# A change to a kernel

A Trainium2 kernel in raw Bass. Each change is traced through the code before it is run; then its result is given, and at the end why.

## The inputs

From the reference program:

~~~python
kernel_name = 'mk_prb_d1_jaxref_r4_e74d09'
~~~

The reference program's inputs, by name, type and shape:

~~~text
L0_attn_x: float32 [4, 2048, 256]
L0_attn_Wq: float32 [256, 256]
L0_attn_bq: float32 [256]
L0_attn_Wk: float32 [256, 256]
L0_attn_bk: float32 [256]
L0_attn_Wv: float32 [256, 256]
L0_attn_bv: float32 [256]
L0_attn_Wo: float32 [256, 256]
L0_attn_bo: float32 [256]
L0_ffn_k0: bool [512, 1024]
L0_ffn_k1: bool [1024, 1024]
L0_ffn_k2: bool [1024, 256]
L0_ffn_s0: float32 []
L0_ffn_s1: float32 []
L0_ffn_s2: float32 []
~~~

## The kernel

This version passes the check below. Parts that the changes do not touch are left out, as marked.

~~~python
from contextlib import ExitStack
import numpy as np
import concourse.bass as bass
from concourse import mybir
ALU = mybir.AluOpType
ACT = mybir.ActivationFunctionType
AX = mybir.AxisListType
F32 = mybir.dt.float32
F32R = mybir.dt.float32r
BF16 = mybir.dt.bfloat16
U8 = mybir.dt.uint8
I32 = mybir.dt.int32
P = 128
B, N, D, H = 4, 2048, 256, 16
DH = D // H
T = B * N
G = B * H
F = 1024
C = 512
NC = T // C
CB = N // C
TT = C // P
DT = D // P
FT = F // P
KT = N // P
PARTS = 2
AUG = 3 * DH
ROWS = AUG + PARTS
EPS = 1e-5
ADDED = 2
SCALE = 1.0 / float(np.sqrt(np.float32(D)))
SAFE = 40.0
THETA = 10000.0
HEADS = 4
PASSES = G // HEADS
STEPS = HEADS * KT
PBUF = 4
BANKS = 3
FFN_FROM = 2
PIECES = 4
SPLIT_AT = 44
SUMS = 2 * FT
FIRST, SECOND, THIRD = range(3)
PROJECT_AT = 6
BURSTS = (2, 1, 2, 2, 1) * 2
ROUNDS = [(KT * j + sum(BURSTS[:n]), BURSTS[n]) for j in range(HEADS) for n in range(len(BURSTS))]
def sums_in(layer):
    return (FT, FT, TT)[layer]
def size_of(layer):
    return (2 * DT, 2 * FT, 2 * FT)[layer]
def spread(total, weights):
    ends = [round(total * sum(weights[:n + 1]) / sum(weights)) for n in range(len(weights))]
    return [e - b for b, e in zip([0] + ends, ends)]
def visits():
    weights = [3, 3, 2] * (BURSTS.count(2) * HEADS)
    counts = [[1, 2] * (FT // 2), [6] * FT, [3] * TT]
    out, at = [], 0
    for layer in (FIRST, SECOND, THIRD):
        for phase, n in enumerate(counts[layer]):
            share = [1, 0][:n] if layer == FIRST else weights[at:at + n]
            part = 0
            for count in spread(size_of(layer), share):
                out.append([(layer, phase, part + m) for m in range(count)])
                part += count
            at += n
    assert len(out) == len(weights)
    return out
def rounds():
    left, out, ends = visits(), [], []
    for at, (first, count) in enumerate(ROUNDS):
        n = 3 if count == 2 else 0
        out.append(left[:n])
        ends.append([(layer, phase) for visit in left[:n] for layer, phase, part in visit if part == size_of(layer) - 1])
        left = left[n:]
    assert not left
    return out, ends
VISITS, ENDS = rounds()
def place(projects, layer, phase):
    if layer == FIRST:
        return phase
    return (FT + 1) * layer + phase + (TT if projects else 0)
PROJECT_PLACE = FT + 1
OUTS = (place(False, THIRD, TT) + 1, place(True, THIRD, TT) + 1)
def swap_number(layer, phase):
    return (FT - 1) * layer + phase
SWAPS = swap_number(THIRD, TT - 1)
def outs_before(i, projects):
    return OUTS[True] * i - CB * TT if projects else OUTS[False] * i
def ahead(b, r, n):
    return (b, r + n) if r + n < CB else (b + 1, r + n - CB)
def exists(last_batch, r, n):
    return not last_batch or r + n < CB
def prepare(nc, a, w, scratch):
    ctx = ExitStack()
    with ctx:
        def sb(name, shape, dt):
            return ctx.enter_context(nc.sbuf_tensor(name, shape, dt))
        def sem(name):
            return ctx.enter_context(nc.semaphore(name))
        x_chunk = sb("x_chunk", [P, 2, TT, D], F32)
        stats = sb("stats", [P, 2, TT, 6], F32)
        mean2 = sb("mean2", [P, 2, TT], F32)
        diff = sb("diff", [P, 2, TT], F32)
        var = sb("var", [P, 2, TT], F32)
        eps = sb("eps", [P, 1], F32)
        minus_one = sb("minus_one", [P, 1], F32)
        std = sb("std", [P, 2, TT], F32)
        rstd = sb("rstd", [P, 2, TT], F32)
        shift_ln = sb("shift_ln", [P, 2, TT], F32)
        xn = sb("xn", [P, 2, TT, D], F32)
        xnT = sb("xnT", [P, 2, DT, C], F32)
        cos = sb("cos", [P, N], F32)
        sin = sb("sin", [P, N], F32)
        wqk = sb("wqk", [P, 2, DT, D], F32)
        wv = sb("wv", [P, DT, D], F32)
        bqk = sb("bqk", [P, 2, DT], F32)
        ident = sb("ident", [P, P], F32)
        per_head_f = sb("per_head_f", [P, 32], F32)
        per_head = sb("per_head", [P, 32], BF16)
        qk = sb("qk", [P, 8, C], F32)
        swapped = sb("swapped", [P, 2, C], F32)
        by_cos = sb("by_cos", [P, 2, C], F32)
        turned = sb("turned", [P, 2, C], F32)
        parts = sb("parts", [P, 2, PARTS, C], F32R)
        square = sb("square", [P, 4, C], BF16)
        norms = sb("norms", [P, C], F32)
        v_sb = sb("v_sb", [P, 2, H, TT, DH], F32)
        k0 = sb("k0", [P, 2 * DT, F], U8)
        k1 = sb("k1", [P, FT, F], U8)
        k2 = sb("k2", [P, FT, D], U8)
        d0 = sb("d0", [P, DT, F], BF16)
        s_in = sb("s_in", [P, 3], F32)
        sign = sb("sign", [P, 3], F32)
        size = sb("size", [P, 3], F32)
        sign2 = sb("sign2", [P, 3], F32)
        sign_n = sb("sign_n", [P, 3], F32)
        scale01 = sb("scale01", [P, 1], F32)
        worst = sb("worst", [P, 1], F32)
        worst_row = sb("worst_row", [1, P], F32)
        prod = sb("prod", [1, P // 2], F32)
        bound2 = sb("bound2", [1, 1], F32)
        bound = sb("bound", [1, 1], F32)
        ones = sb("ones", [1, G], F32)
        fill = sb("fill", [G, N], F32R)
        zero = sb("zero", [G, N], F32R)
        bcol = sb("bcol", [G, 1], F32)
        ps_t = ctx.enter_context(nc.psum_tensor("ps_t", [P, DT, C], F32))
        ps_p = ctx.enter_context(nc.psum_tensor("ps_p", [P, 2, C], F32))
        ps_v = ctx.enter_context(nc.psum_tensor("ps_v", [P, TT, D], F32))
        ps_n = ctx.enter_context(nc.psum_tensor("ps_n", [P, 2, C], F32))
        chunk_loaded = [sem(f"chunk_loaded{u}") for u in range(2)]
        ident_loaded = sem("ident_loaded")
        weights_loaded = sem("weights_loaded")
        tables_loaded = sem("tables_loaded")
        ffn_loaded = sem("ffn_loaded")
        stat_done = sem("stat_done")
        stat_step = sem("stat_step")
        rstd_done = sem("rstd_done")
        var_ready = sem("var_ready")
        std_ready = sem("std_ready")
        ln_ready = sem("ln_ready")
        consts_ready = sem("consts_ready")
        scales_step = sem("scales_step")
        signs_ready = sem("signs_ready")
        d0_ready = sem("d0_ready")
        xn_ready = sem("xn_ready")
        xn_used = sem("xn_used")
        xnT_ready = sem("xnT_ready")
        xnT_stored = [sem(f"xnT_stored{u}") for u in range(2)]
        proj_ready = sem("proj_ready")
        qk_ready = sem("qk_ready")
        square_ready = sem("square_ready")
        v_done = sem("v_done")
        norm_done = sem("norm_done")
        v_ready = sem("v_ready")
        store_begun = sem("store_begun")
        v_stored = [sem(f"v_stored{u}") for u in range(2)]
        swap_begun = sem("swap_begun")
        swap_done = sem("swap_done")
        turn_step = sem("turn_step")
        turn_done = sem("turn_done")
        split_step = sem("split_step")
        parts_ready = sem("parts_ready")
        parts_stored = [sem(f"parts_stored{u}") for u in range(2)]
        norm_used = sem("norm_used")
        bound_step = sem("bound_step")
        worst_ready = sem("worst_ready")
        worst_turned = sem("worst_turned")
        bound2_ready = sem("bound2_ready")
        bound_ready = sem("bound_ready")
        bound_spread = sem("bound_spread")
        fill_ready = sem("fill_ready")
        fill_stored = sem("fill_stored")
        x_c = a["x"].rearrange("b (r t p) d -> b r p t d", p=P, t=TT)
        q_out = scratch["q"].rearrange("a (b m p) (r n) -> b m r p a n", b=B, p=P, n=C)
        k_out = scratch["k"].rearrange("a (b m p) (r n) -> b m r p a n", b=B, p=P, n=C)
        xnT_out = scratch["xnT"].rearrange("c (k p) n -> c p k n", p=P)
        v_out = scratch["v"].rearrange("(b h) p (r t) d -> b r p h (t d)", b=B, r=CB)
        block = ctx.enter_context(nc.Block())
        @block.sync
        def _(sp):
            sp.dma_start(ident[:], a["ident"]).then_inc(ident_loaded, 16)
            for n, name in enumerate(("Wq", "Wk")):
                sp.dma_start(wqk[:, n], a[name].rearrange("(k p) n -> p k n", p=P)).then_inc(weights_loaded, 16)
            for n, name in enumerate(("bq", "bk")):
                sp.dma_start(bqk[:, n], a[name].rearrange("(m p) -> p m", p=P), allow_slow_non_contiguous=True).then_inc(weights_loaded, 16)
            sp.dma_start(per_head_f[:], a["per_head"]).then_inc(weights_loaded, 16)
# ... lines 208 to 222 left out
            with sp.Fori(0, B) as b:
                for r in range(CB):
# ... lines 225 to 227 left out
                    for j in range(4):
# ... lines 229 to 232 left out
                        sp.wait_ge(parts_ready, 16 * b + (4 * r + j + 3))
                        sp.dma_start((q_out if j < DT else k_out)[b, j % DT, r], parts[:, j % 2].bitcast(F32)).then_inc(parts_stored[j % 2], 16)
            sp.wait_ge(fill_ready, 2)
            sp.dma_start(scratch["shift"][0], fill[:].bitcast(F32)).then_inc(fill_stored, 16)
# ... lines 237 to 242 left out
        def _(act):
            for u in range(2):
                act.dma_start(x_chunk[:, u], x_c[0, u]).then_inc(chunk_loaded[u], 16)
            def deviation(n, u):
                act.wait_ge(var_ready, n + 1)
                nc.scalar.activation(std[:, u], var[:, u], ACT.Sqrt, bias=eps[:, 0:1], scale=1.0 / D).then_inc(std_ready, 1)
            def normalise(b, r):
                u = r % 2
                act.wait_ge(ln_ready, 4 * b + (r + 1))
                act.wait_ge(xn_used, 4 * b + (r + 1))
                for t in range(TT):
                    last = nc.scalar.activation(xn[:, u, t], x_chunk[:, u, t], ACT.Identity,
                                                bias=shift_ln[:, u, t:t + 1], scale=rstd[:, u, t:t + 1])
                last.then_inc(xn_ready, 1)
            def load_x(b, r, then):
                u = r % 2
                act.wait_ge(xn_ready, 4 * b + (r + 1))
                act.dma_start(x_chunk[:, u], x_c[then[0], then[1]]).then_inc(chunk_loaded[u], 16)
            def transposed(b, r):
                u = r % 2
                act.wait_ge(xn_used, 4 * b + (r + 3))
                act.wait_ge(xnT_stored[u], 32 * b + 16 * (r // 2 + 1))
                nc.scalar.activation(xnT[:, u].rearrange("p k n -> p (k n)"), ps_t[:].rearrange("p k n -> p (k n)"),
                                     ACT.Copy).then_inc(xnT_ready, 1)
# ... lines 267 to 272 left out
            def batch(b, last_batch):
                for r in range(CB):
                    act.wait_ge(weights_loaded, 16 * 6)
                    for j in range(4):
                        if j == 1 and exists(last_batch, r, 1):
                            deviation(4 * b + (r + 1), 1 - r % 2)
                        if j == 3 and exists(last_batch, r, 1):
                            normalise(*ahead(b, r, 1))
                            if exists(last_batch, r, 3):
# ... lines 282 to 295 left out
                    if last_batch:
                        part = slice(r * FT // CB, (r + 1) * FT // CB)
                        if r < DT:
                            nc.scalar.activation(w["w0"][:, r], d0[:, r], ACT.Copy, scale=sign[:, 0:1])
# ... lines 300 to 313 left out
            def turn(b, r):
                u = r % 2
                pe.wait_ge(xn_ready, 4 * b + (r + 1))
                for t in range(TT):
                    for k in range(DT):
                        last = nc.tensor.transpose(ps_t[:, k, t * P:(t + 1) * P], xn[:, u, t, k * P:(k + 1) * P], ident[:])
                last.then_inc(xn_used, 1)
# ... lines 321 to 378 left out
        def _(dve):
            steps = [0]
            def done(ins, on=None):
                steps[0] += 1
                ins.then_inc(bound_step, 1)
                dve.wait_ge(bound_step, steps[0])
# ... lines 385 to 408 left out
            def factors(bb, rr):
                u, n = rr % 2, 4 * bb + rr
                dve.wait_ge(std_ready, n + 1)
                nc.vector.reciprocal(rstd[:, u], std[:, u]).then_inc(rstd_done, 1)
                dve.wait_ge(rstd_done, n + 1)
                nc.vector.scalar_tensor_tensor(out=shift_ln[:, u], in0=mean2[:, u], scalar=-0.5, in1=rstd[:, u],
                                               op0=ALU.mult, op1=ALU.mult).then_inc(ln_ready, 1)
# ... lines 416 to 419 left out
            def swap(b, n):
                dve.wait_ge(qk_ready, 16 * b + (n + 1))
                dve.wait_ge(turn_done, 16 * b + (n + 7))
                dve.sem_inc(swap_begun, 1)
                nc.vector.stream_shuffle(swapped[:, n % 2], qk[:, n % 8], [i ^ 1 for i in range(32)]).then_inc(swap_done, 1)
            def keep_norms(b, r):
                dve.wait_ge(norm_done, 4 * b + (r + 2))
                dve.wait_ge(norm_used, 4 * b + (r + 2))
                nc.vector.tensor_tensor(norms[:], norms[:], ps_n[:, r % 2], ALU.max).then_inc(norm_used, 1)
            def split(b, n):
                x, p = turned[:, n % 2], parts[:, n % 2]
                if n % 4 == ADDED:
                    dve.wait_ge(turn_done, 16 * b + (n + 8))
                    dve.wait_ge(turn_step, 32 * b + (2 * n + 2))
                    dve.wait_ge(parts_ready, 16 * b + (n + 1))
                    nc.vector.tensor_tensor(x, by_cos[:, n % 2], swapped[:, n % 2], ALU.add).then_inc(turn_done, 1)
                dve.wait_ge(turn_done, 16 * b + (n + 9))
                dve.wait_ge(parts_stored[n % 2], 128 * b + 16 * (n // 2 + 1))
                nc.vector.tensor_copy(p[:, 0], x).then_inc(split_step, 1)
                dve.wait_ge(split_step, 16 * b + (n + 1))
                nc.vector.tensor_tensor(p[:, 1], x, p[:, 0].bitcast(F32), ALU.subtract).then_inc(parts_ready, 1)
            def bound_scores():
                dve.wait_ge(worst_turned, 1)
                done(nc.vector.tensor_copy(worst_row[:], ps_t[0:1, 0, 0:P]))
                done(nc.vector.tensor_tensor(prod[:], worst_row[:, 0:P // 2], worst_row[:, P // 2:P], ALU.mult))
                nc.vector.tensor_reduce(bound2[:], prod[:], AX.X, ALU.max).then_inc(bound2_ready, 1)
                dve.wait_ge(bound2_ready, 1)
                nc.vector.tensor_scalar(w["loose"][:], bound2[:], (SAFE / SCALE) ** 2, 0.0, ALU.is_le, ALU.is_equal).then_inc(fill_ready, 1)
            def spread_bound():
                dve.wait_ge(bound_spread, 1)
                done(nc.vector.tensor_scalar(bcol[:], ps_t[0:G, 1, 0:1], -1.0, None, ALU.mult))
                nc.vector.tensor_scalar(fill[:], zero[:].bitcast(F32), bcol[:, 0:1], None, ALU.add).then_inc(fill_ready, 1)
            def batch(b, last_batch):
                for r in range(CB):
# ... lines 454 to 461 left out
                    if exists(last_batch, r, 2):
                        factors(*ahead(b, r, 2))
                    if not another:
                        keep_norms(b, r)
                        dve.wait_ge(norm_used, NC + 2)
                        nc.vector.tensor_reduce(worst[:], norms[:], AX.X, ALU.max).then_inc(worst_ready, 1)
                        split(b, n + 2)
                        bound_scores()
                    else:
                        split(b, n + 2)
                    if another:
# ... lines 473 to 475 left out
                    if another:
                        swap(b, n + 5)
                    else:
                        spread_bound()
            sums(0, 1)
            swap(0, 0)
            factors(0, 1)
            swap(0, 1)
            dve.wait_ge(ffn_loaded, 16 * 6)
            nc.vector.tensor_tensor(d0[:], k0[:, 0:DT], k0[:, DT:2 * DT], ALU.subtract).then_inc(d0_ready, 1)
            done(nc.vector.tensor_scalar(sign2[:], s_in[:], 0.0, 2.0, ALU.is_ge, ALU.mult))
            done(nc.vector.tensor_scalar(sign[:], sign2[:], -1.0, None, ALU.add))
            done(nc.vector.tensor_tensor(size[:], s_in[:], sign[:], ALU.mult))
            done(nc.vector.tensor_scalar(sign2[:], sign[:], 2.0, None, ALU.mult))
            done(nc.vector.tensor_scalar(scale01[:], size[:, 0:1], size[:, 1:2], 8.0, ALU.mult, ALU.mult))
            done(nc.vector.tensor_tensor(w["scale"][:], scale01[:], s_in[:, 2:3], ALU.mult))
            nc.vector.tensor_scalar(sign_n[:], sign[:], -1.0, None, ALU.mult).then_inc(signs_ready, 1)
            with dve.Fori(0, B - 1) as b:
                batch(b, False)
            batch(B - 1, True)
def maxima(nc, w, scratch):
    ctx = ExitStack()
    with ctx:
        def sb(name, shape, dt):
            return ctx.enter_context(nc.sbuf_tensor(name, shape, dt))
        def sem(name):
            return ctx.enter_context(nc.semaphore(name))
        q_rows = sb("max_q_rows", [AUG, N], F32R)
        k_rows = sb("max_k_rows", [AUG, N], F32R)
        least = sb("least", [P, KT], F32)
        parts = sb("least_parts", [P, PARTS, KT], F32R)
        ps = ctx.enter_context(nc.psum_tensor("ps_max", [P, 2, N], F32))
        rows_loaded = sem("max_rows_loaded")
        scores_ready = sem("max_scores_ready")
        scores_used = sem("max_scores_used")
        split_step = sem("max_split_step")
        shift_ready = sem("max_shift_ready")
        shift_stored = sem("max_shift_stored")
        shift_out = scratch["shift"].rearrange("a g (t p) -> g a p t", p=P)
        block = ctx.enter_context(nc.Block())
        @block.sync
        def _(sp):
            loose = sp.value_load(w["loose"][0:1, 0:1], min_val=0, max_val=1)
            with sp.If(loose > 0):
                with sp.Fori(0, G) as g:
                    sp.wait_ge(scores_ready, KT * g + KT)
                    k_head, q_head = heads_of(scratch)
                    sp.dma_start(k_rows[0:2 * DH, :].bitcast(F32), k_head[g]).then_inc(rows_loaded, 16)
                    sp.dma_start(k_rows[2 * DH:AUG, :].bitcast(F32), k_head[g, 0]).then_inc(rows_loaded, 16)
                    sp.dma_start(q_rows[0:2 * DH, :].bitcast(F32), q_head[g, 0:1].broadcast_to([2, DH, N])).then_inc(rows_loaded, 16)
                    sp.dma_start(q_rows[2 * DH:AUG, :].bitcast(F32), q_head[g, 1]).then_inc(rows_loaded, 16)
                    sp.wait_ge(shift_ready, g + 1)
                    for n in range(PARTS):
                        sp.dma_start(shift_out[g, n], parts[:, n].bitcast(F32), allow_slow_non_contiguous=True).then_inc(shift_stored, 16)
                sp.wait_ge(shift_stored, 16 * PARTS * (G + 1))
        @block.tensor
        def _(pe):
            loose = pe.value_load(w["loose"][0:1, 0:1], min_val=0, max_val=1)
            with pe.If(loose > 0):
                pe.sem_inc(scores_ready, KT)
                with pe.Fori(0, G) as g:
                    pe.wait_ge(rows_loaded, 16 * 4 * g + 16 * 4)
                    for t in range(KT):
                        pe.wait_ge(scores_used, KT * g + (t + 1))
                        for c in range(CB):
                            last = nc.tensor.matmul(ps[:, t % 2, c * C:(c + 1) * C], q_rows[:, t * P:(t + 1) * P],
                                                    k_rows[:, c * C:(c + 1) * C], start=True, stop=True)
                        last.then_inc(scores_ready, 1)
                pe.wait_ge(scores_used, KT * G + 2)
        @block.vector
        def _(dve):
            loose = dve.value_load(w["loose"][0:1, 0:1], min_val=0, max_val=1)
            with dve.If(loose > 0):
                dve.sem_inc(scores_used, 2)
                dve.sem_inc(shift_stored, 16 * PARTS)
                with dve.Fori(0, G) as g:
                    for t in range(KT):
                        dve.wait_ge(scores_ready, KT * g + (KT + t + 1))
                        nc.vector.tensor_reduce(least[:, t:t + 1], ps[:, t % 2], AX.X, ALU.max, negate=True).then_inc(scores_used, 1)
                    dve.wait_ge(scores_used, KT * g + (KT + 2))
                    dve.wait_ge(shift_stored, 16 * PARTS * g + 16 * PARTS)
                    nc.vector.tensor_copy(parts[:, 0], least[:]).then_inc(split_step, 1)
                    dve.wait_ge(split_step, g + 1)
                    nc.vector.tensor_tensor(parts[:, 1], least[:], parts[:, 0].bitcast(F32), ALU.subtract).then_inc(shift_ready, 1)
GROUP_ROWS = P // 2
LOADS = 2 * (2 + 4)
def heads_of(scratch):
    return (scratch[name].rearrange("a (g d) n -> g a d n", d=DH) for name in ("k", "q"))
def load_rows(sp, scratch, g, q_rows, k_rows, loaded):
    k_head, q_head = heads_of(scratch)
    shift = scratch["shift"].rearrange("a g (h w n) -> g w a h n", w=2, n=C)
    q_half = scratch["q"].rearrange("a (g d) (h w n) -> g a w d h n", d=DH, w=2, n=C)
    for w in range(2):
        at = GROUP_ROWS * w
        sp.dma_start(k_rows[at:at + 2 * DH, :].bitcast(F32), k_head[g]).then_inc(loaded, 16)
        sp.dma_start(k_rows[at + 2 * DH:at + AUG, :].bitcast(F32), k_head[g, 0]).then_inc(loaded, 16)
        sp.dma_start(q_rows[at:at + DH].bitcast(F32), q_half[g, 0, w]).then_inc(loaded, 16)
        sp.dma_start(q_rows[at + DH:at + 2 * DH].bitcast(F32), q_half[g, 0, w]).then_inc(loaded, 16)
        sp.dma_start(q_rows[at + 2 * DH:at + AUG].bitcast(F32), q_half[g, 1, w]).then_inc(loaded, 16)
        sp.dma_start(q_rows[at + AUG:at + ROWS].bitcast(F32), shift[g, w]).then_inc(loaded, 16)
def attend(nc, a, w, scratch, out):
    ctx = ExitStack()
    with ctx:
        def sb(name, shape, dt):
            return ctx.enter_context(nc.sbuf_tensor(name, shape, dt))
        def sem(name):
            return ctx.enter_context(nc.semaphore(name))
        k_rows = sb("k_rows", [P, 2, N], F32R)
        q_rows = sb("q_rows", [P, 2, CB // 2, C], F32R)
        v_ones = sb("v_ones", [P, 2, KT, 2 * DH], F32)
        probs = sb("probs", [P, PBUF, N], F32)
        heads = sb("heads", [P, 2, C], F32)
        sums = sb("sums", [P, 2, C], F32)
        xT = sb("xT", [P, DT, C], F32)
        xT_hi = sb("xT_hi", [P, DT, C], F32R)
        xT_lo = sb("xT_lo", [P, DT, C], F32R)
        h1_hi = sb("h1_hi", [P, FT, C], F32R)
        h1_lo = sb("h1_lo", [P, FT, C], F32R)
        h2_hi = sb("h2_hi", [P, FT, C], F32R)
        h2_lo = sb("h2_lo", [P, FT, C], F32R)
        rest = sb("rest_sum", [P, TT, D], F32)
        bo = sb("bo", [P, D], F32)
        wo = sb("wo", [P, DT, D], F32)
        bv = sb("bv", [P, DT], F32)
        headsT = sb("headsT", [P, DT, C], F32)
        y = sb("y", [P, TT, D], F32)
        carry = (xT[:, 0], headsT[:, 0])
        bv_wide = y[:, 0].rearrange("p (k n) -> p k n", k=DT)
        last_headsT = probs[:, :, 0:DT * C].rearrange("p r (k n) -> p r k n", k=DT)
        last_y = probs[:, :, DT * C:DT * C + TT * D].rearrange("p r (t d) -> p r t d", t=TT)
        ps_s = ctx.enter_context(nc.psum_tensor("ps_s", [P, 2, 2, C], F32))
        ps_o = ctx.enter_context(nc.psum_tensor("ps_o", [P, C], F32))
        ps_f = ctx.enter_context(nc.psum_tensor("ps_f", [P, BANKS, C], F32))
        rows_loaded = [sem(f"rows_loaded{u}") for u in range(2)]
        v_loaded = [sem(f"v_loaded{u}") for u in range(2)]
        consts_loaded = sem("out_consts_loaded")
        xT_loaded = sem("xT_loaded")
        x_loaded = sem("x_loaded")
        y_loaded = sem("y_loaded")
        last_loaded = [sem(f"last_loaded{r}") for r in range(CB)]
        bv_spread = sem("bv_spread")
        bias_made = sem("bias_made")
        bias_ready = sem("bias_ready")
        rows_set = sem("rows_set")
        ones_set = sem("ones_set")
        turn_begun = sem("turn_begun")
        scores_ready = sem("scores_ready")
        probs_ready = sem("probs_ready")
        pv_done = sem("pv_done")
        raw_ready = sem("raw_ready")
        tail_begun = sem("tail_begun")
        sums_spread = sem("sums_spread")
        sums_inverted = sem("sums_inverted")
        heads_ready = sem("heads_ready")
        heads_stored = [sem(f"heads_stored{u}") for u in range(2)]
        xT_high = sem("xT_high")
        xT_split = sem("xT_split")
        half_done = sem("half_done")
        group_done = sem("group_done")
        carry_added = sem("carry_added")
        high_ready = sem("high_ready")
        group_used = sem("group_used")
        rest_ready = sem("rest_ready")
        rest_stored = sem("rest_stored")
        y_stored = sem("y_stored")
        last_done = sem("last_done")
        last_ready = sem("last_ready")
        v_src = scratch["v"]
        out_rows = scratch["heads"].rearrange("(g d) n -> g d n", d=DH)
        xT_src = scratch["xnT"].rearrange("(b r) (k p) n -> b r p k n", r=CB, p=P)
        x_src = a["x"].rearrange("b (r t p) d -> b r p t d", p=P, t=TT)
        rest_out = scratch["rest"].rearrange("(b r t p) d -> b r p t d", b=B, p=P, t=TT)
        heads_src = scratch["heads"].rearrange("(b k p) (r n) -> b r p k n", b=B, p=P, n=C)
        y_out = out.rearrange("b (r t p) d -> b r p t d", p=P, t=TT)
        block = ctx.enter_context(nc.Block())
        @block.sync
        def _(sp):
            def load_head(g, u):
                load_rows(sp, scratch, g, q_rows[:, u], k_rows[:, u], rows_loaded[u])
            def load_v(g, u):
                sp.dma_start(v_ones[:, u, :, 0:DH], v_src[g]).then_inc(v_loaded[u], 16)
            def store_head(i, j):
                u = j % 2
                sp.wait_ge(heads_ready, HEADS * i + (j + 1))
                for c in range(CB):
                    sp.dma_start(out_rows[HEADS * i + j, :, c * C:(c + 1) * C], heads[32 * c:32 * c + DH, u]).then_inc(heads_stored[u], 16)
            def one_pass(b, r, last):
                i = CB * b + r
                projects = b > 0
                sp.wait_ge(rest_stored, 16 * i + 16)
                sp.sem_inc(turn_begun, 1)
                sp.dma_start(rest[:], x_src[b, r]).then_inc(x_loaded, 16)
                if projects:
                    for u in range(2):
                        sp.wait_ge(heads_stored[u], 2 * 16 * CB * CB * b + 16 * CB)
                        sp.sem_inc(turn_begun, 1)
                    sp.wait_ge(y_stored, 16 * i - 16 * (CB - 1))
                    sp.sem_inc(turn_begun, 1)
                    sp.dma_start(headsT[:], heads_src[b - 1, r]).then_inc(y_loaded, 16)
                    sp.dma_start(y[:], rest_out[b - 1, r]).then_inc(y_loaded, 16)
                for j in range(HEADS):
                    u = j % 2
                    if not last or j < 2:
                        sp.wait_ge(scores_ready, 2 * STEPS * i + 2 * KT * (j + 1))
                        load_head(HEADS * i + (j + 2), u)
                        sp.wait_ge(pv_done, STEPS * i + (KT * (j + 1) + PBUF))
                        sp.sem_inc(turn_begun, 1)
                        load_v(HEADS * i + (j + 2), u)
                    if j == 1 and not last:
                        sp.wait_ge(xT_split, i + 1)
                        sp.wait_ge(group_used, outs_before(i, projects) + place(projects, FIRST, FT) + 1 + BANKS)
                        sp.sem_inc(turn_begun, 1)
                        sp.dma_start(xT[:], xT_src[b, r + 1] if r < CB - 1 else xT_src[b + 1, 0]).then_inc(xT_loaded, 16)
                    if j == 2 and projects:
                        sp.wait_ge(group_used, outs_before(i, True) + PROJECT_PLACE + TT + BANKS)
                        sp.sem_inc(turn_begun, 1)
                        sp.dma_start(y_out[b - 1, r], y[:]).then_inc(y_stored, 16)
                    if j >= 1:
                        store_head(i, j - 1)
                sp.wait_ge(group_used, outs_before(i, projects) + OUTS[projects] + BANKS)
                sp.sem_inc(turn_begun, 1)
                sp.dma_start(rest_out[b, r], rest[:]).then_inc(rest_stored, 16)
                store_head(i, HEADS - 1)
            sp.wait_ge(rows_set, 1)
            load_head(0, 0)
            sp.dma_start(bo[:], a["bo"].rearrange("(o n) -> o n", o=1).broadcast_to([P, D])).then_inc(consts_loaded, 16)
            sp.dma_start(bv[:], a["bv"].rearrange("(k p) -> p k", p=P), allow_slow_non_contiguous=True).then_inc(consts_loaded, 16)
            sp.dma_start(wo[:], a["Wo"].rearrange("(k p) n -> p k n", p=P)).then_inc(consts_loaded, 16)
            load_v(0, 0)
            sp.dma_start(xT[:], xT_src[0, 0]).then_inc(xT_loaded, 16)
            load_head(1, 1)
            load_v(1, 1)
            sp.sem_inc(rest_stored, 16)
            sp.sem_inc(y_stored, 16)
            sp.sem_inc(heads_stored[0], 16 * CB)
            sp.sem_inc(heads_stored[1], 16 * CB)
            for b in range(B):
                for r in range(CB):
                    one_pass(b, r, b == B - 1 and r == CB - 1)
            sp.wait_ge(rest_stored, 16 * (PASSES + 1))
            for u in range(2):
                sp.wait_ge(heads_stored[u], 16 * CB * (G // 2 + 1))
            for r in range(CB):
                sp.dma_start(last_headsT[:, r], heads_src[B - 1, r]).then_inc(last_loaded[r], 16)
                sp.dma_start(last_y[:, r], rest_out[B - 1, r]).then_inc(last_loaded[r], 16)
            for r in range(CB):
                sp.wait_ge(last_ready, TT * (r + 1))
                sp.dma_start(y_out[B - 1, r], last_y[:, r]).then_inc(y_stored, 16)
            sp.wait_ge(y_stored, 16 * (NC + 1))
        @block.scalar
        def _(act):
            def exponentials(i, s):
                for half in range(2):
                    act.wait_ge(scores_ready, 2 * STEPS * i + (2 * s + half + 1))
                    if half == 0:
                        act.wait_ge(pv_done, STEPS * i + (s + 1))
                    nc.scalar.activation(probs[:, s % PBUF, half * 2 * C:(half + 1) * 2 * C],
                                         ps_s[:, half].rearrange("p c n -> p (c n)"), ACT.Exp, scale=SCALE).then_inc(probs_ready, 1)
            for i in range(PASSES):
                for s in range(STEPS):
                    exponentials(i, s)
        @block.tensor
        def _(pe):
            def scores(i, s, half):
                j, t = s // KT, s % KT
                u = j % 2
                if t == 0 and half == 0:
                    pe.wait_ge(rows_loaded[u], 16 * LOADS * 2 * i + 16 * LOADS * (j // 2 + 1))
                pe.wait_ge(probs_ready, 2 * STEPS * i + (2 * s + half + 1))
                for w in range(2):
                    rows = slice(GROUP_ROWS * w, GROUP_ROWS * w + ROWS)
                    last = nc.tensor.matmul(ps_s[:, half, w], k_rows[rows, u, t * P:(t + 1) * P],
                                            q_rows[rows, u, half], start=True, stop=True)
                last.then_inc(scores_ready, 1)
            def weigh(i, s):
                j, t = s // KT, s % KT
                u = j % 2
                if t == 0 and s == 0:
                    pe.wait_ge(ones_set, 1)
                if t == 0:
                    pe.wait_ge(v_loaded[u], 32 * i + 16 * (j // 2 + 1))
                    pe.wait_ge(raw_ready, HEADS * i + (j + 2))
                pe.wait_ge(probs_ready, 2 * STEPS * i + (2 * s + 4))
                for c in range(CB):
                    last = nc.tensor.matmul(ps_o[32 * c:32 * c + 2 * DH], v_ones[:, u, t], probs[:, s % PBUF, c * C:(c + 1) * C],
                                            start=(t == 0), stop=(t == KT - 1))
                last.then_inc(pv_done, 1)
            def out_used(i, projects, at):
                pe.wait_ge(group_used, outs_before(i, projects) + max(at + 1, BANKS))
            def beside(i, projects, layer, phase, part):
                at = place(projects, layer, phase)
                size = size_of(layer)
                if part == 0:
                    out_used(i, projects, at + 1)
                    if layer == FIRST and phase == 0:
                        pe.wait_ge(xT_split, i + 1)
                    if phase > 0:
                        pe.wait_ge(half_done, SWAPS * i + swap_number(layer, phase))
                if phase == 0 and layer > FIRST and part in (0, 2 * (FT - 2)):
                    pe.wait_ge(group_used, outs_before(i, projects) + place(projects, layer - 1, FT if part else FT - 2) + 1 + BANKS)
                k, low = part // 2, part % 2
                for half in range(2):
                    n = phase if half == 0 else (phase - 1) % sums_in(layer)
                    rows = slice(GROUP_ROWS * half, GROUP_ROWS * (half + 1))
                    bank = ps_f[:, (at + 1 - half) % BANKS]
                    if layer == FIRST:
                        to, lhs, rhs = bank, w0[rows, k, n * P:(n + 1) * P], (xT_hi, xT_lo)[low][rows, k]
                    elif layer == SECOND:
                        to, lhs, rhs = bank, w1[rows, k, n * P:(n + 1) * P], (h1_hi, h1_lo)[low][rows, k]
                    else:
                        to, lhs, rhs = bank[:, 0:D], (h2_hi, h2_lo)[low][rows, k, n * P:(n + 1) * P], w2[rows, k]
                    begins = part == 0 and (half == 0 or phase == 0)
                    ends = part == size - 1 and (half == 1 or phase == sums_in(layer) - 1)
                    last = nc.tensor.matmul(to, lhs, rhs, start=begins, stop=ends)
                    if ends:
                        last.then_inc(group_done, 1)
                    elif part == size - 1:
                        last.then_inc(half_done, 1)
            def project(i):
                pe.wait_ge(y_loaded, 32 * i - 32 * (CB - 1))
                for t in range(TT):
                    at = PROJECT_PLACE + t
                    out_used(i, True, at)
                    for k in range(DT):
                        last = nc.tensor.matmul(ps_f[:, at % BANKS, 0:D], headsT[:, k, t * P:(t + 1) * P], wo[:, k],
                                                start=(k == 0), stop=(k == DT - 1))
                    last.then_inc(group_done, 1)
            def one_pass(i, projects, last=False):
                for n, (first, count) in enumerate(ROUNDS):
                    for m in range(2 * count):
                        ahead_by = first + FFN_FROM + m // 2
                        if ahead_by < STEPS or not last:
                            scores(i, ahead_by, m % 2)
                        visit = m if count == 2 else m - 1
                        if 0 <= visit < len(VISITS[n]):
                            for layer, phase, part in VISITS[n][visit]:
                                beside(i, projects, layer, phase, part)
                    if projects and n == PROJECT_AT:
                        project(i)
                    for m in range(count):
                        weigh(i, first + m)
            w0, w1, w2 = w["w0"], w["w1"], w["w2"]
            pe.sem_inc(pv_done, PBUF)
            for s in range(FFN_FROM):
# ... lines 820 to 826 left out
            for i in range(PASSES):
                one_pass(i, i >= CB, last=i == PASSES - 1)
            pe.wait_ge(group_used, outs_before(PASSES, True) + BANKS)
            pe.wait_ge(raw_ready, G + 2)
            for r in range(CB):
                pe.wait_ge(last_loaded[r], 32)
                for t in range(TT):
                    if r > 0:
                        pe.wait_ge(last_ready, TT * (r - 1) + t + 1)
                    bank = (ps_f[:, t] if t < BANKS else ps_o)[:, 0:D]
                    for k in range(DT):
                        last = nc.tensor.matmul(bank, last_headsT[:, r, k, t * P:(t + 1) * P], wo[:, k], start=(k == 0), stop=(k == DT - 1))
# ... lines 839 to 844 left out
            def one_pass(i):
                for j in range(HEADS):
                    u = j % 2
                    if j == 0:
                        pool.wait_ge(x_loaded, 16 * i + 16)
                        for t in range(TT):
                            add = nc.gpsimd.tensor_tensor(rest[:, t], rest[:, t], bo[:], ALU.add)
                        add.then_inc(rest_ready, 1)
                    pool.wait_ge(sums_inverted, PIECES * HEADS * i + PIECES * (j + 1))
                    nc.gpsimd.tensor_tensor(heads[:, u], heads[:, u], sums[:, u], ALU.mult).then_inc(heads_ready, 1)
# ... lines 855 to 857 left out
        def _(dve):
            def finish(i, j):
                u = j % 2
                dve.wait_ge(heads_stored[u], 32 * CB * i + 16 * CB * (j // 2 + 1))
                dve.wait_ge(pv_done, STEPS * i + (KT * (j + 1) + PBUF))
                nc.vector.tensor_copy(heads[:, u], ps_o[:]).then_inc(raw_ready, 1)
                dve.wait_ge(raw_ready, HEADS * i + (j + 3))
                dve.sem_inc(tail_begun, 1)
                nc.vector.stream_shuffle(sums[:, u], heads[:, u], [DH] * 32).then_inc(sums_spread, 1)
            def invert(i, j, piece):
                at = sums[:, j % 2, piece * (C // PIECES):(piece + 1) * (C // PIECES)]
                dve.wait_ge(sums_spread, HEADS * i + (j + 1))
                nc.vector.reciprocal(at, at).then_inc(sums_inverted, 1)
            def keep(i, projects, layer):
                bank = ps_f[:, place(projects, layer, 0) % BANKS]
                dve.wait_ge(group_done, outs_before(i, projects) + place(projects, layer, 0) + 1)
                if layer == THIRD:
                    dve.wait_ge(rest_ready, i + 1)
                    add_rest(bank, TT - 1).then_inc(group_used, 1)
                else:
                    nc.vector.tensor_copy(carry[layer], bank).then_inc(group_used, 1)
            def add_rest(bank, t):
                return nc.vector.scalar_tensor_tensor(out=rest[:, t], in0=bank[:, 0:D], scalar=w["scale"][:, 0:1], in1=rest[:, t],
                                                      op0=ALU.mult, op1=ALU.add)
            def take(i, projects, layer, n):
                final = n >= sums_in(layer) - 2
                at = place(projects, layer, n + 1)
                bank = ps_f[:, at % BANKS]
                dve.wait_ge(group_done, outs_before(i, projects) + (place(projects, layer, sums_in(layer)) if final else at) + 1)
                if layer == THIRD:
                    if n == TT - 1:
                        dve.wait_ge(group_used, outs_before(i, projects) + place(projects, layer, 0) + 1 + BANKS)
                    add_rest(bank, n).then_inc(group_used, 1)
                    return
                if n == FT - 1:
                    dve.wait_ge(group_used, outs_before(i, projects) + place(projects, layer, 0) + 1 + BANKS)
                    nc.vector.tensor_tensor(carry[layer], bank, carry[layer], ALU.add).then_inc(carry_added, 1)
                    dve.wait_ge(carry_added, 2 * i + layer + 1)
                    bank = carry[layer]
                hi, lo = ((h1_hi, h1_lo), (h2_hi, h2_lo))[layer]
                hi, lo = hi[:, n], lo[:, n]
                nc.vector.tensor_scalar(hi, bank, 0.0, None, ALU.max).then_inc(high_ready, 1)
                dve.wait_ge(high_ready, SUMS * i + (FT * layer + n + 1))
                nc.vector.scalar_tensor_tensor(out=lo, in0=bank, scalar=0.0, in1=hi.bitcast(F32),
                                               op0=ALU.max, op1=ALU.subtract).then_inc(group_used, 1)
            def take_projected(i):
                dve.wait_ge(y_loaded, 32 * i - 32 * (CB - 1))
                for t in range(TT):
                    at = PROJECT_PLACE + t
                    dve.wait_ge(group_done, outs_before(i, True) + at + 1)
                    nc.vector.tensor_tensor(y[:, t], ps_f[:, at % BANKS, 0:D], y[:, t], ALU.add).then_inc(group_used, 1)
            def split(i):
                dve.wait_ge(xT_loaded, 16 * i + 16)
                nc.vector.tensor_copy(xT_hi[:], xT[:]).then_inc(xT_high, 1)
                dve.wait_ge(xT_high, i + 1)
                nc.vector.tensor_tensor(xT_lo[:], xT[:], xT_hi[:].bitcast(F32), ALU.subtract).then_inc(xT_split, 1)
            def one_pass(i, projects, last=False):
                for n, (first, count) in enumerate(ROUNDS):
                    j, ended = first // KT, first + count
                    if ended % KT == 0:
                        finish(i, j)
                    for layer, phase in ENDS[n]:
                        if phase == 0:
                            keep(i, projects, layer)
                        else:
                            take(i, projects, layer, phase - 1)
                        if phase == sums_in(layer) - 1:
                            take(i, projects, layer, phase)
                    if projects and n == PROJECT_AT:
                        take_projected(i)
                    piece = n % (len(ROUNDS) // HEADS)
                    if HEADS * i + j > 0 and piece < PIECES:
                        invert(*((i, j - 1) if j > 0 else (i - 1, HEADS - 1)), piece)
                    if first <= SPLIT_AT < ended and not last:
                        split(i + 1)
            nc.vector.memset(k_rows[:].bitcast(F32), 1.0).then_inc(rows_set, 1)
# ... lines 934 to 941 left out
            dve.wait_ge(bias_ready, 1)
            dve.sem_inc(group_used, BANKS)
            for i in range(PASSES):
                one_pass(i, i >= CB, last=i == PASSES - 1)
            for piece in range(PIECES):
                invert(PASSES - 1, HEADS - 1, piece)
            for r in range(CB):
                for t in range(TT):
                    bank = (ps_f[:, t] if t < BANKS else ps_o)[:, 0:D]
                    dve.wait_ge(last_done, TT * r + t + 1)
                    nc.vector.tensor_tensor(last_y[:, r, t], bank, last_y[:, r, t], ALU.add).then_inc(last_ready, 1)
def layer(nc, a, out):
    def dram(name, shape, dt):
        return nc.dram_tensor(name, shape, dt, kind="Internal").ap()
# ... lines 956 to 964 left out
    with ExitStack() as ctx:
        w = {
            "w0": ctx.enter_context(nc.sbuf_tensor("ffn_w0", [P, DT, F], F32R)),
            "w1": ctx.enter_context(nc.sbuf_tensor("ffn_w1", [P, FT, F], F32R)),
            "w2": ctx.enter_context(nc.sbuf_tensor("ffn_w2", [P, FT, D], F32R)),
            "scale": ctx.enter_context(nc.sbuf_tensor("ffn_scale", [P, 1], F32)),
            "loose": ctx.enter_context(nc.sbuf_tensor("loose", [1, 1], I32)),
# ... lines 972 to 975 left out
def tables():
    inv = np.float32(1.0) / np.float32(THETA) ** (np.arange(0, DH, 2, dtype=np.float32) / np.float32(DH))
    angle = np.arange(N, dtype=np.float32)[None, :] * np.repeat(inv.astype(np.float32), 2)[:, None]
    sign = np.where(np.arange(DH) % 2 == 0, np.float32(-1), np.float32(1))[:, None]
    cos = np.tile(np.cos(angle), (P // DH, 1)).astype(np.float32)
    sin = np.tile(np.sin(angle) * sign, (P // DH, 1)).astype(np.float32)
    same = (np.arange(P)[:, None] // DH == np.arange(32)[None, :] // (32 * DH // P)).astype(np.float32)
    return {"cos": cos, "sin": sin, "ident": np.eye(P, dtype=np.float32), "per_head": same}
INPUTS = {"x": "L0_attn_x", "Wq": "L0_attn_Wq", "bq": "L0_attn_bq", "Wk": "L0_attn_Wk", "bk": "L0_attn_bk", "Wv": "L0_attn_Wv",
          "bv": "L0_attn_bv", "Wo": "L0_attn_Wo", "bo": "L0_attn_bo", "k0": "L0_ffn_k0", "k1": "L0_ffn_k1", "k2": "L0_ffn_k2",
          "s0": "L0_ffn_s0", "s1": "L0_ffn_s1", "s2": "L0_ffn_s2"}
def kernel(**inputs):
# ... lines 988 to 998 left out
    for name, x in arrays.items():
        args[name[3:]] = nc.dram_tensor(name, x.shape, mybir.dt.from_np(x.dtype), kind="ExternalInput").ap()
    out = nc.dram_tensor("out_y", (B, N, D), F32, kind="ExternalOutput").ap()
    layer(nc, args, out)
    r = run_bass_kernel_spmd(nc, [arrays], core_ids=[0])
    return r.results[0]["out_y"]
~~~

## The check

Each version is built for the chip and then run in the instruction-level simulator with its race detector on. The run must end, and the outputs must be finite and agree with the reference within bounds. A version can fail by a data race, a semaphore race, a deadlock, NaN or inf, wrong values, a read of memory that it has not written, or a refusal by the build. The simulator fills memory that was never written with NaN and refuses most reads of bytes that still belong to an earlier tile.

## Change 1, to the kernel above

~~~diff
--- before.py
+++ after.py
@@ -38,11 +38,11 @@
 BANKS = 3
 FFN_FROM = 2
 PIECES = 4
-SPLIT_AT = 44
+SPLIT_AT = 59
 SUMS = 2 * FT
 FIRST, SECOND, THIRD = range(3)
-PROJECT_AT = 6
 BURSTS = (2, 1, 2, 2, 1) * 2
+PROJECT_AT = 3 * len(BURSTS) + 4
 ROUNDS = [(KT * j + sum(BURSTS[:n]), BURSTS[n]) for j in range(HEADS) for n in range(len(BURSTS))]
 def sums_in(layer):
     return (FT, FT, TT)[layer]
@@ -76,10 +76,8 @@
     return out, ends
 VISITS, ENDS = rounds()
 def place(projects, layer, phase):
-    if layer == FIRST:
-        return phase
-    return (FT + 1) * layer + phase + (TT if projects else 0)
-PROJECT_PLACE = FT + 1
+    return (FT + 1) * layer + phase + (TT if projects and layer == THIRD else 0)
+PROJECT_PLACE = 2 * (FT + 1)
 OUTS = (place(False, THIRD, TT) + 1, place(True, THIRD, TT) + 1)
 def swap_number(layer, phase):
     return (FT - 1) * layer + phase
@@ -599,7 +597,7 @@
         bv = sb("bv", [P, DT], F32)
         headsT = sb("headsT", [P, DT, C], F32)
         y = sb("y", [P, TT, D], F32)
-        carry = (xT[:, 0], headsT[:, 0])
+        carry = (xT[:, 0], xT[:, 1])
         bv_wide = y[:, 0].rearrange("p (k n) -> p k n", k=DT)
         last_headsT = probs[:, :, 0:DT * C].rearrange("p r (k n) -> p r k n", k=DT)
         last_y = probs[:, :, DT * C:DT * C + TT * D].rearrange("p r (t d) -> p r t d", t=TT)
@@ -681,17 +679,17 @@
                         sp.wait_ge(pv_done, STEPS * i + (KT * (j + 1) + PBUF))
                         sp.sem_inc(turn_begun, 1)
                         load_v(HEADS * i + (j + 2), u)
-                    if j == 1 and not last:
+                    if j >= 1:
+                        store_head(i, j - 1)
+                    if j == 2 and not last:
                         sp.wait_ge(xT_split, i + 1)
-                        sp.wait_ge(group_used, outs_before(i, projects) + place(projects, FIRST, FT) + 1 + BANKS)
+                        sp.wait_ge(group_used, outs_before(i, projects) + place(projects, SECOND, FT) + 1 + BANKS)
                         sp.sem_inc(turn_begun, 1)
                         sp.dma_start(xT[:], xT_src[b, r + 1] if r < CB - 1 else xT_src[b + 1, 0]).then_inc(xT_loaded, 16)
                     if j == 2 and projects:
                         sp.wait_ge(group_used, outs_before(i, True) + PROJECT_PLACE + TT + BANKS)
                         sp.sem_inc(turn_begun, 1)
                         sp.dma_start(y_out[b - 1, r], y[:]).then_inc(y_stored, 16)
-                    if j >= 1:
-                        store_head(i, j - 1)
                 sp.wait_ge(group_used, outs_before(i, projects) + OUTS[projects] + BANKS)
                 sp.sem_inc(turn_begun, 1)
                 sp.dma_start(rest_out[b, r], rest[:]).then_inc(rest_stored, 16)
~~~

### Trace

1. The diff, hunk by hunk.
   - `SPLIT_AT` goes 44 → 59, which moves DVE's `split(i + 1)` (xT, xT_hi, xT_lo).
   - `PROJECT_AT` goes 6 → `3 * len(BURSTS) + 4`. This moves `project` on PE and `take_projected` on DVE (headsT, y, ps_f).
   - `place` puts SECOND directly after FIRST. `PROJECT_PLACE` becomes `2 * (FT + 1)`; together these alter, in a projecting pass, SECOND's ps_f banks and the `group_done`/`group_used` targets of SECOND and the projection.
   - `carry[1]` moves from headsT[:, 0] to xT[:, 1].
   - On SP, `store_head(i, j - 1)` comes before the xT load. That load moves from j == 1 to j == 2 and waits on SECOND's place.

2. New numbers with FT = 8, TT = 4, BANKS = 3.
   - In a projecting pass, FIRST holds places 0..8, SECOND 9..17, projection 18..21, THIRD 22..26, and `OUTS[True]` = 27.
   - In a non-projecting pass THIRD is 18..22 and `OUTS[False]` = 23.
   - `outs_before(4, True)` = 27*4 - 16 = 92 = 23*4, so the pass boundary agrees.

3. Where the layers fall among the rounds. Each head has 10 rounds, and the offsets with count 2 are 0, 2, 3, 5, 7, 8. Such a round takes 3 visits.
   - FIRST has (1+2)*4 = 12 visits, so 4 rounds: 0, 2, 3, 5.
   - SECOND has 6*8 = 48 visits, so 16 rounds: 7, 8, then six in head 1, six in head 2 (to 28), then 30 and 32.
   - THIRD has 3*4 = 12 visits, so rounds 33, 35, 37, 38, one phase each.
   - The sum is 24 rounds, as `assert not left` wants.
   - The old `PROJECT_AT` 6 lay between rounds 5 and 7, matching places 9..12 between FIRST and SECOND.

4. The carry in xT[:, 1]. Does its write meet a reader of xT? `keep` for SECOND runs on DVE after `group_done`, which PE raises only after passing `xT_split` i + 1, so split(i) has finished reading xT. The next load of xT waits for `group_used` at place 17 + 1 + 3 = 21 above the base. That is the use raised by `take(.., SECOND, 7)`, the last reader of the carry. The read-back after the add waits on `carry_added`, and the add waits for the keep's `group_used`. This area is ordered.

5. `SPLIT_AT` = 59. Round 37 has first = 48 + 11 = 59 and count 2, so exactly one round matches. DVE there waits for `xT_loaded`. SP issues that load at j == 2, after `pv_done` for 48 steps and after SECOND's uses, which DVE raises in round 32. Round 32 precedes 37 on DVE, so no cycle appears. xT_hi and xT_lo were last read in FIRST, whose `group_done` values DVE has already waited for.

6. The moved `store_head`. With SP held at j == 2 until round 32, `finish(i, 3)` at round 39 needs `heads_stored[1]` to include head 1 of this pass. That store is now issued before the hold. `finish(i, 2)` at round 29 needs head 0's store, issued at j == 1. The reordering serves the later wait and does not block.

7. Passes 0 to 3 at THIRD phase 0. place = 18, and PE's `out_used(i, projects, at + 1)` waits for `group_used` at base + max(20, 3) = base + 20. DVE can reach base + 9 + 9 + 3 = base + 21. The wait is met. The h2 waits, base + 15 + 1 + 3 = base + 19 and later base + 17 + 1 + 3 = base + 21, are met too. DVE's `keep` then gets `group_done` 19. These passes run.

8. Does the projection fall between SECOND and THIRD in the round order, as its places 18..21 require? `PROJECT_AT` = 3*10 + 4 = 34. SECOND ends in round 32, but THIRD phase 0 sits in round 33, already before 34. So PE issues place 22/23 work before `project`.

9. Pass 4 (i = 4, base 92), PE, round 33. `beside(4, True, THIRD, 0, 0)` has at = 22, and `out_used` is called with 23, so the code is `pe.wait_ge(group_used, 92 + max(24, 3))` = 116.
   - The increments available are BANKS = 3 at the start, 92 from four passes, FIRST 1 keep + 8 takes = 9, and SECOND 9. The total is 113.
   - The next DVE increments would come from `keep(THIRD)` in round 33 or `take_projected` in round 34.

10. DVE in pass 4, round 33. `ENDS[33]` holds (THIRD, 0), since its last part is in that round. `keep` therefore waits `group_done >= 92 + 22 + 1` = 115. PE has raised 92 + 18 = 110, and its further increments come only after the blocked wait. `take_projected` follows later on the same stream, so its four uses cannot arrive first. PE waits for 116 at 113, and DVE waits for 115 at 110.

11. Could another engine raise either semaphore? In the printed lines `group_used` is incremented only by DVE and `group_done` only by PE. SP only waits: its y_out store wants base + 18 + 4 + 3 = 117. ACT and PE's scores stop behind PE. Some PE, Pool and DVE set-up lines are left out, but the passing code's counts leave no spare increments there. Even past PE's wait, DVE would still need five more `group_done`.

12. Weighing. The carry, split and store moves are ordered, and passes 0..3 complete. In the first projecting pass the program order (THIRD phase 0, then projection) contradicts the place order, with both sides three or more counts short. This happens on every schedule, and no earlier race or bad value was found. The forecast is a hang between PE and DVE in pass 4, round 33.

Verdict before the run: it deadlocks (chance of passing: 3 in 100).

### Result

The version deadlocked.

~~~text
DeadlockException: Deadlock detected!
simulate(): machine quiescent with 18 timeline(s) still parked — deadlock:
  core 0 I-14757: parked on SemWait { wait: SyncWait { sync_type: semaphore, id: 187, ant_name: Some("group_used"), wait_mode: sem_ge_imm, wait_value: Some(116), wait_reg: None }, receive_overhead_ns: 12 }
  core 0 I-2665: parked on SemWait { wait: SyncWait { sync_type: semaphore, id: 187, ant_name: Some("group_used"), wait_mode: sem_ge_imm, wait_value: Some(117), wait_reg: None }, receive_overhead_ns: 0 }
  core 0 I-28549: parked on SemWait { wait: SyncWait { sync_type: semaphore, id: 177, ant_name: Some("sums_inverted"), wait_mode: sem_ge_imm, wait_value: Some(76), wait_reg: None }, receive_overhead_ns: 35 }
[cut]
~~~

## Trying a fix

Steps 8 to 10 found the fault: `PROJECT_AT` = 34 follows THIRD's round 33. In the message, `group_used` 116 is PE's wait of step 9 and 117 is SP's `y_out` wait; the rest is cut. Projection must sit in round 32, after SECOND's visits.

~~~diff
--- before.py
+++ after.py
@@ -43,5 +43,5 @@
 FIRST, SECOND, THIRD = range(3)
 BURSTS = (2, 1, 2, 2, 1) * 2
-PROJECT_AT = 3 * len(BURSTS) + 4
+PROJECT_AT = 3 * len(BURSTS) + 2
 ROUNDS = [(KT * j + sum(BURSTS[:n]), BURSTS[n]) for j in range(HEADS) for n in range(len(BURSTS))]
 def sums_in(layer):
~~~

Round 32 finishes places 9 to 17, then projection takes 18 to 21 and THIRD starts at 22. PE's last projection wait, base + 22, is met by DVE's first projected take. SP issues the xT load at base + 21 before waiting for base + 25, both reached in round 32. The remaining risk is a race on the moved carry or in left-out set-up lines; the printed waits order the carry. Chance of passing: 90 in 100.

The patched version passed the check.

The run passes, so it bears out round 32 for the projection together with the moved `carry`, split and store lines, none tested alone; it was not run on a chip. The patch cures the order fault and gives up no part of the change. "the rest is cut" is false: `sums_inverted` 76, Pool's wait for head 2 of pass 4, is printed too.

## Why change 1 failed

The rule comes from the code: `group_done` and `group_used` targets count places in order, so PE and DVE must issue the stages in the order in which `place` and `PROJECT_PLACE` number them. Before the change, `PROJECT_AT = 6` kept that order. A chip would hang too, since the Trainium skill's page on debugging hangs lists unsatisfiable semaphore waits as a cause.

The trace in hindsight. Steps 8 to 10 decided it, and they hold. The message bears out PE's target of step 9, and SP's as step 11 computed it. The `sums_inverted` wait was not forecast but fits DVE stopped in round 33, before the last `invert` piece of that head. Step 11 leaned partly on left-out set-up lines, "leave no spare increments there"; the reported waits fit that. The failing run stops in pass 4, so it shows the `carry`, split and store orders of steps 4 to 6 only up to there; the patched version keeps all those lines, `SPLIT_AT` = 59 included, and passes.

To carry over. When a stage moves to a new place in a cumulative semaphore numbering, expand the schedule and confirm that both engines issue it between the same neighbours as its places, including in the first pass that runs it.
